# A change to a kernel

A Trainium2 kernel in raw Bass for eight cores. Each change is traced through the code before it is run; then its result is given, and at the end why.

## The inputs

From the reference program:

~~~python
kernel_name = 'mk_seq_postln_d1_jaxref_1024_b1b399'
~~~

The reference program's inputs, by name, type and shape, before any split over the cores:

~~~text
L0_attn_x: float32 [4, 4096, 1024]
L0_attn_ln1_g: float32 [1024]
L0_attn_ln1_b: float32 [1024]
L0_attn_wq: float32 [1024, 1024]
L0_attn_wk: float32 [1024, 1024]
L0_attn_wv: float32 [1024, 1024]
L0_attn_wo: float32 [1024, 1024]
L0_attn_bo: float32 [1024]
L0_attn_ln2_g: float32 [1024]
L0_attn_ln2_b: float32 [1024]
L0_attn_w_ff1: float32 [1024, 4096]
L0_attn_b_ff1: float32 [4096]
L0_attn_w_ff2: float32 [4096, 1024]
L0_attn_b_ff2: float32 [1024]
L0_attn_w_d: float32 [1024, 1024]
L0_attn_b_d: float32 [1024]
L0_ffn_w_gate: int32 [3072, 1024]
L0_ffn_w_up: int32 [3072, 1024]
L0_ffn_w_down: int32 [1024, 3072]
~~~

## The kernel

This version passes the check below. Parts that the changes do not touch are left out, as marked.

~~~python
import numpy as np
import ml_dtypes
from contextlib import ExitStack
import concourse.bass as bass
import concourse.mybir as mybir
from concourse.bass_utils import run_bass_kernel_spmd
F32 = mybir.dt.float32
BF16 = mybir.dt.bfloat16
I32 = mybir.dt.int32
AF = mybir.ActivationFunctionType
ALU = mybir.AluOpType
AX = mybir.AxisListType
BF = ml_dtypes.bfloat16
D = 1024
N = 4096
NOWN = 2048
EPS = 1e-5
S127 = float(np.float32(1.0 / 127.0))
KB = 1024
RSQ = float(0x5f3759df - 0x400000 - 2 ** 31)
class Signal:
    def __init__(self, nc, es, name, events, step=1):
        self.name = name
        self.sem = es.enter_context(nc.semaphore(name))
        self.step = step
        self.events = list(events)
        self.value = {k: step * (n + 1) for n, k in enumerate(self.events)}
# ... lines 28 to 32 left out
    def at(self, event):
        return self, self.value[event]
# ... lines 35 to 38 left out
    def wait_ge(self, sig, value):
        if self.passed.get(sig.name, 0) < value:
            self.passed[sig.name] = value
            self.e.wait_ge(sig.sem, value)
def build_nc():
    nc = bass.Bass("TRN2", target_bir_lowering=False)
    es = ExitStack()
# ... lines 46 to 53 left out
    wg_d = nc.dram_tensor("wgT", [3 * 128, 8192], BF16, kind="ExternalInput")
    wu_d = nc.dram_tensor("wuT", [3 * 128, 8192], BF16, kind="ExternalInput")
    wn_d = nc.dram_tensor("wdT", [3 * 128, 8192], BF16, kind="ExternalInput")
# ... lines 57 to 61 left out
    def at(name, cols, dtype, off):
        return nc.alloc_sbuf_tensor_at(name, [128, cols], dtype, offset=base + off)
    oR, oT, oS3, oS4, oS0, oS1, oS2, oG, oXA, oBI, oM = [
        k * KB for k in (0, 64, 96, 112, 128, 144, 160, 176, 192, 200, 204)]
    R = at("R", 16384, F32, oR)
    T = at("T", 16384, BF16, oT)
# ... lines 68 to 71 left out
    QT = at("QT", 16384, BF16, oS3)
    xsA = at("xsA", 8192, F32, oS3)
    xsB = at("xsB", 2048, F32, oS2 + 8 * KB)
    S = {k: at("S%d" % k, 8192, BF16, o)
         for k, o in ((0, oS0), (1, oS1), (2, oS2), (3, oS3), (4, oS4))}
    HT = [at("HT%d" % k, 4096, BF16, oG + 8 * KB * k) for k in range(2)]
    CT = at("CT", 2048, BF16, oXA)
    xh2 = at("xh2", 8192, BF16, oS0)
    GB = [at("GB%d" % k, 4096, BF16, oG + 8 * KB * k) for k in range(2)]
    qn = at("qn", 2048, BF16, oXA)
    Sbc = at("Sbc", 1024, F32, oXA + 4 * KB)
    xsD = at("xsD", 2048, F32, oXA)
    acc = at("acc", 1024, F32, oBI)
    BI = at("BI", 1024, F32, oBI)
    x2b = at("x2b", 3072, BF16, oS2)
# ... lines 87 to 92 stand in the diff
    qs = at("qs", 32, F32, oM + 1344)
    iv = at("iv", 16, F32, oM + 1472)
# ... lines 95 to 103 stand in the diff
    G1, G2, B2, BF1, B1, CEPS = 0, 8, 16, 24, 56, 64
    lcol = lambda L, k: ln[:, 24 * (L % 8) + k:24 * (L % 8) + k + 1]
    MU, VAR, NM, RS, SH, TMP = 12, 13, 14, 15, 16, 17
# ... lines 107 to 123 left out
    wk4 = S[0][:, :].rearrange("p (q c n) -> p q c n", q=4, c=8)
    gs = lambda c, hf: T[:, c * 2048 + hf * 1024:c * 2048 + hf * 1024 + 512]
    rrow = lambda i: R[:, i * 1024:(i + 1) * 1024]
    xd = lambda i: xsD[:, (i % 2) * 1024:(i % 2 + 1) * 1024]
    x2b_of = lambda i: x2b[:, (i % 3) * 1024:(i % 3 + 1) * 1024]
    x2T_of = lambda i: x2T[:, (i % 3) * 1024:(i % 3 + 1) * 1024]
# ... lines 130 to 135 stand in the diff
    qpair = lambda i: 1 if i < 28 else i % 2
    def gpair(g, c):
# ... lines 138 to 157 left out
    spair, wpair = {}, {}
    pk = 16
    for n in range(12):
        for t in range(4):
            pk += 1
            spair[n, t] = pk % 2
    for s in range(18):
        if s < 16:
            pk += 1
            spair[12 + s // 4, s % 4] = pk % 2
# ... lines 168 to 184 stand in the diff
        return Signal(nc, es, "d_" + name, events, 16)
    d_pv, d_ones, d_bo, d_bf2, d_bd = [dsig(k) for k in ("pv", "ones", "bo", "bf2", "bd")]
    d_xa = [dsig("xa%d" % k, (k, k + 8)) for k in range(8)]
    d_xb = [dsig("xb%d" % k, range(16 + k, 32, 2)) for k in range(2)]
    d_wk = [dsig("wk%d" % k) for k in range(4)]
# ... lines 190 to 198 stand in the diff
        [dsig("qt%d" % k, (26 + k,)) for k in range(2, 6)]
# ... lines 200 to 211 stand in the diff
    v_ht = sig("v_ht", [(j, c) for j in range(9) for c in range(4, 8)])
    v_hs = sig("v_hs", [(u, f) for u in range(3, 8) for f in range(4)])
# ... lines 214 to 217 left out
    v_gs = sig("v_gs", [(c, hf) for hf in range(2) for c in range(8)])
    v_bw = sig("v_bw", (0,))
# ... lines 220 to 236 stand in the diff
    a_ga = sig("a_ga", range(3))
# ... lines 238 to 244 stand in the diff
    a_ge = sig("a_ge", [(n, hc) for n in range(16) for hc in range(8)])
# ... lines 246 to 256 stand in the diff
    p_g = sig("p_g", [(g, c) for g in range(3) for c in range(8)])
    p_on = sig("p_on", (0,))
    p_gl = sig("p_gl", [(c, hf) for hf in range(2) for c in range(8)])
    p_bw = sig("p_bw", (0,))
    p_cx = sig("p_cx", range(4))
# ... lines 262 to 271 stand in the diff
        if u == 0:
# ... lines 273 to 280 left out
    def tensor_program(e):
        pe = Engine(e)
        free = {}
        def take(*banks):
            for b in banks:
                if b in free:
                    pe.wait_ge(*free[b])
        trb = [0]
        def transpose_tile(j):
            for hb in range(2):
# ... lines 291 to 296 left out
                for k in range(4):
                    c = 4 * hb + k
                    mm = e.transpose(pb[:, k * 128:(k + 1) * 128],
# ... lines 300 to 303 left out
        def k_quarter(i, q):
# ... lines 305 to 308 left out
            for c in range(8):
                pe.wait_ge(*ht_ready(i, c))
                mm = e.matmul(bank(b)[:, 0:256], htc(i, c), wk4[:, q, c, :],
# ... lines 312 to 431 left out
        def second(n, tile, ws, wt):
            pr = spair[n, tile]
            take(2 * pr, 2 * pr + 1)
            pe.wait_ge(*w_in(wt))
            for hc in range(8):
                pe.wait_ge(*(a_ge.at((n, hc)) if n < 16 else v_g.at((n - 16, hc))))
                for hf in range(2):
                    mm = e.matmul(
                        P[pr][:, hf * 512:(hf + 1) * 512],
                        GB[n % 2][:, hc * 512 + tile * 128:hc * 512 + tile * 128 + 128],
                        S[ws][:, hc * 1024 + hf * 512:hc * 1024 + hf * 512 + 512],
                        start=(hc == 0), stop=(hc == 7))
            mm.then_inc(*p_s((n, tile)))
            free[2 * pr] = free[2 * pr + 1] = v_r.at((n, tile))
        def wd_tile(i):
# ... lines 447 to 450 left out
            for c in range(8):
                for hf in range(2):
                    mm = e.matmul(
# ... lines 454 to 459 left out
        def gated(n, hc, sw, wt, done, freed):
            t = n % 4
            b = frot[fk[0] % 4]
            fk[0] += 1
            take(b)
            pe.wait_ge(*w_in(wt))
            for j in range(4 * t, 4 * t + 4):
                pe.wait_ge(*d_row[j].at("x3"))
            for c in range(8):
                mm = e.matmul(
                    bank(b), S[sw][:, c * 1024 + hc * 128:c * 1024 + hc * 128 + 128],
                    T[:, c * 2048 + t * 512:c * 2048 + t * 512 + 512],
# ... lines 472 to 487 stand in the diff
        k_quarter(0, 0)
# ... lines 489 to 513 left out
        for i in range(28, 32):
            q_tile(i)
            if i == 29:
# ... lines 517 to 519 left out
                for hf in range(2):
                    mm = e.matmul(P[2][:, hf * 512:(hf + 1) * 512], ones[:, :],
# ... lines 522 to 540 left out
        for hc in range(8):
            ff1(0, hc)
        for n in range(12):
            for hc in range(8):
                ff1(n + 1, hc)
            for tile in range(4):
                second(n, tile, s_f2[n // 4], "f2_%d" % (n // 4))
        for s in range(20):
            if s < 16:
                second(12 + s // 4, s % 4, s_f2[3], "f2_3")
            for k in range(2):
# ... lines 552 to 573 stand in the diff
            if L < 8:
                return
            if L - 8 < 32:
                ve.wait_ge(*a_rs.at(L - 8))
            elif L - 8 < 48:
                ve.wait_ge(*a_xh.at(L - 8 - 32))
            elif L - 8 < 64:
                ve.wait_ge(*a_xr.at(L - 8 - 48))
            else:
                ve.wait_ge(*a_y.at(L - 8 - 64))
        def ln_stats(L, src):
            o = 24 * (L % 8)
            ln_slot_free(L)
            e.bn_stats(ln[:, o:o + 6], src[:, 0:512])
            e.bn_stats(ln[:, o + 6:o + 12], src[:, 512:1024]).then_inc(*v_bn(L))
            ve.wait_ge(*v_bn.at(L))
            e.bn_aggr(ln[:, o + 12:o + 14], ln[:, o:o + 12]).then_inc(*v_ag(L))
        def newton(L):
            mu, v, h, y, z, sh = [lcol(L, k) for k in (MU, VAR, NM, RS, TMP, SH)]
            hi, yi = h.bitcast(I32), y.bitcast(I32)
            ve.wait_ge(*v_ag.at(L))
            e.tensor_scalar(h, v, EPS, 0.5, ALU.add, ALU.mult).then_inc(*v_nt((L, 0)))
            ve.wait_ge(*v_nt.at((L, 0)))
            e.tensor_scalar(yi, hi, 1, None, ALU.logical_shift_right).then_inc(*v_nt((L, 1)))
            ve.wait_ge(*v_nt.at((L, 1)))
            e.tensor_scalar(yi, yi, -1.0, RSQ, ALU.mult, ALU.add).then_inc(*v_nt((L, 2)))
            for k in range(3):
                ve.wait_ge(*v_nt.at((L, 2 + 2 * k)))
                e.tensor_scalar(z, y, h, y, ALU.mult, ALU.mult).then_inc(*v_nt((L, 3 + 2 * k)))
                ve.wait_ge(*v_nt.at((L, 3 + 2 * k)))
                e.tensor_scalar(y, z, -1.5, y, ALU.add, ALU.mult).then_inc(*v_nt((L, 4 + 2 * k)))
            ve.wait_ge(*v_nt.at((L, 8)))
            e.tensor_scalar(sh, mu, y, -1.0, ALU.mult, ALU.mult).then_inc(*v_nt((L, 9)))
# ... lines 607 to 693 left out
        def cw(h):
# ... lines 695 to 698 left out
            e.tensor_scalar(S[1][:, m * 1024:(m + 1) * 1024], P[cwpair[h][1]][:, :],
                            iv[:, m:m + 1], None, ALU.mult).then_inc(*v_cw(m))
        def neg_mean(L):
            ve.wait_ge(*v_ag.at(L))
            e.tensor_scalar(lcol(L, NM), lcol(L, MU), -1.0, None, ALU.mult).then_inc(*v_nm(L))
        def attn_ln(i):
            ve.wait_ge(*p_o.at(i))
            ve.wait_ge(*g_bo.at(i))
            e.tensor_tensor(rrow(i), P[opair(i)][:, :], rrow(i), ALU.add).then_inc(*v_o(i))
# ... lines 708 to 713 stand in the diff
            ve.wait_ge(*p_s.at((n, tile)))
            if n < 4:
                ve.wait_ge(*g_b2.at(i))
            elif 16 <= n < 20:
# ... lines 718 to 728 stand in the diff
            ve.wait_ge(*a_x2.at(i))
            e.tensor_tensor(rrow(i), P[wpair[i]][:, :], xd(i), ALU.add).then_inc(*v_u(i))
            ve.wait_ge(*v_u.at(i))
            ln_stats(48 + i, rrow(i))
            if i < 14:
                newton(48 + i)
        fk = [8]
        def gate_up(n, hc, b):
            dst = GB[n % 2][:, hc * 512:(hc + 1) * 512]
            src = dst if n == 0 else slh(8 * n + hc)
            ve.wait_ge(*a_si.at((n, hc)))
            ve.wait_ge(*p_up.at((n, hc)))
            if n > 0:
                ve.wait_ge(*p_s.at((16 + n - 2, 3)))
            e.scalar_tensor_tensor(dst, src, S127 * S127, bank(b),
                                   ALU.mult, ALU.mult).then_inc(*v_g((n, hc)))
        def last_tile():
            r15 = rrow(15)
# ... lines 747 to 754 stand in the diff
            ve.wait_ge(*v_lb.at(3))
            o = 24 * (78 % 8)
            e.bn_aggr(ln[:, o + 12:o + 14], l4[:, 0:24]).then_inc(*v_ag(78))
            r = rrow(14)[:, 0:512]
            ve.wait_ge(*a_t.at("sh"))
            e.tensor_scalar(r, r, l4[:, 28:29], l4[:, 29:30],
                            ALU.mult, ALU.add).then_inc(*v_end(14))
            ve.wait_ge(*a_rs.at(78))
            for k in range(2):
                r = r15[:, k * 512:(k + 1) * 512]
                e.tensor_scalar(r, r, lcol(78, MU), lcol(78, RS),
                                ALU.subtract, ALU.mult).then_inc(*v_end("y%d" % k))
# ... lines 767 to 832 left out
        for s in range(20):
            if s < 16:
                second(12 + s // 4, s % 4)
            else:
                for k in range(2):
                    gate_up(0, 2 * (s - 16) + k, frot[fk[0] % 4])
                    fk[0] += 1
                if s in (17, 18):
# ... lines 841 to 863 stand in the diff
            ac.wait_ge(*v_ag.at(L))
            ac.wait_ge(*d_pv.at(0))
            e.activation(lcol(L, TMP), lcol(L, VAR), AF.Ln,
                         bias=pcol(CEPS, 0)).then_inc(*a_ln(L))
            ac.wait_ge(*a_ln.at(L))
            e.activation(lcol(L, RS), lcol(L, TMP), AF.Exp, scale=-0.5).then_inc(*a_rs(L))
        def shift(L):
            ac.wait_ge(*a_rs.at(L))
            ac.wait_ge(*v_nm.at(L))
            e.activation(lcol(L, SH), lcol(L, NM), AF.Identity,
                         scale=lcol(L, RS)).then_inc(*a_sh(L))
# ... lines 875 to 890 left out
        def exp_quarter(i, q):
# ... lines 892 to 894 left out
            e.activation(er(i)[:, q * 256:(q + 1) * 256], bank(b)[:, 0:256], AF.Exp,
                         scale=0.25).then_inc(*a_ex((i, q)))
# ... lines 897 to 902 left out
        def g_first(c):
            ac.wait_ge(*p_g.at((0, c)))
            e.activation(Ga[:, c * 1024:(c + 1) * 1024], P[gpair(0, c)][:, :], AF.Identity,
                         scale=pcol(G1, c)).then_inc(*a_ga(c))
# ... lines 907 to 938 left out
        def scale_h2(k, c):
# ... lines 940 to 942 left out
            e.activation(r, r, AF.Identity, bias=pcol(B2, c),
                         scale=pcol(G2, c)).then_inc(*a_h2((k, c)))
# ... lines 945 to 961 left out
        def x3_act(i):
# ... lines 963 to 966 left out
            e.activation(x3b_of(i), rrow(i), AF.Identity, bias=lcol(L, SH),
                         scale=lcol(L, RS)).then_inc(*a_x3(i))
            ac.wait_ge(*a_x3.at(i))
            e.activation(rrow(i), rrow(i), AF.Identity, bias=lcol(L, SH),
                         scale=lcol(L, RS)).then_inc(*a_xr(i))
        def silu(n, hc, b):
            ac.wait_ge(*p_gt.at((n, hc)))
            if n == 0:
                ac.wait_ge(*p_s.at((14, 3)))
                dst = GB[0][:, hc * 512:(hc + 1) * 512]
            else:
                dst = slh(8 * n + hc)
                if 8 * n + hc >= 10:
# ... lines 980 to 989 stand in the diff
                ac.wait_ge(*a_sh.at(L))
            e.activation(rrow(i), rrow(i), AF.Identity, bias=lcol(L, SH),
                         scale=lcol(L, RS)).then_inc(*a_y(i))
# ... lines 993 to 999 stand in the diff
            e.activation(junk[:, :], r, AF.Square, bias=nm, accum_out=s2).then_inc(*a_t("sq"))
            ac.wait_ge(*a_t.at("sq"))
            e.activation(lv, s2, AF.Ln, bias=pcol(CEPS, 0),
                         scale=1.0 / 1024.0).then_inc(*a_t("lv"))
            ac.wait_ge(*a_t.at("lv"))
            e.activation(rs, lv, AF.Exp, scale=-0.5).then_inc(*a_t("rs"))
            ac.wait_ge(*a_t.at("rs"))
            e.activation(sh, nm, AF.Identity, scale=rs).then_inc(*a_t("sh"))
        def last_tile():
            L = 78
            ac.wait_ge(*v_ag.at(L))
            e.activation(lcol(L, TMP), lcol(L, VAR), AF.Ln,
                         bias=pcol(CEPS, 0)).then_inc(*a_ln(L))
            ac.wait_ge(*a_ln.at(L))
            e.activation(lcol(L, RS), lcol(L, TMP), AF.Exp, scale=-0.5).then_inc(*a_rs(L))
            r = rrow(14)[:, 512:1024]
            ac.wait_ge(*a_t.at("sh"))
            e.activation(r, r, AF.Identity, bias=l4[:, 29:30],
                         scale=l4[:, 28:29]).then_inc(*a_t("y"))
            ac.wait_ge(*a_t.at("y"))
            e.dma_start(y_d[14 * 128:15 * 128, 512:1024], r).then_inc(*d_y2(0))
# ... lines 1021 to 1062 left out
        for hc in range(8):
# ... lines 1064 to 1070 left out
        for s in range(20):
# ... lines 1072 to 1078 left out
            elif s < 16:
                for k in range(2):
                    silu(0, 2 * (s - 12) + k, frot[fk[0] % 4])
# ... lines 1082 to 1096 stand in the diff
        gp = Engine(e)
        summed = [0]
        def sums(upto, i):
            while summed[0] < upto:
                k = summed[0]
                gp.wait_ge(*exps(i))
                gp.wait_ge(*exps(k))
                if k == 0:
                    e.tensor_copy(acc[:, :], er(0)).then_inc(*g_ac(0))
                else:
                    gp.wait_ge(*g_ac.at(k - 1))
                    e.tensor_tensor(acc[:, :], acc[:, :], er(k), ALU.add).then_inc(*g_ac(k))
                summed[0] += 1
        def add_bo(i):
            gp.wait_ge(*d_row[i].at("xc"))
            gp.wait_ge(*d_bo.at(0))
            e.tensor_tensor(rrow(i), rrow(i), BI[:, :], ALU.add).then_inc(*g_bo(i))
        def add_bff2(i):
            gp.wait_ge(*d_bf2.at(0))
            gp.wait_ge(*a_xh.at(i))
            e.tensor_tensor(rrow(i), rrow(i), BI[:, :], ALU.add).then_inc(*g_b2(i))
        def add_bd(i):
            gp.wait_ge(*d_xd[i % 2].at(i))
            gp.wait_ge(*d_bd.at(0))
# ... lines 1121 to 1126 stand in the diff
            e.dma_start(S[0][:, q * 2048:(q + 1) * 2048],
                        wk_d[:, q * 2048:(q + 1) * 2048]).then_inc(*d_wk[q](0))
        gp.wait_ge(*x_turn(15).at(15))
        load(1, wq_d, 0, "wq")
        for i in range(12, 32):
            sums(min(2 * (i - 11), i + 1), i)
        gp.wait_ge(*p_k.at(31))
        load(0, wv_d, 0, "wv")
        gp.wait_ge(*p_g.at((2, 7)))
        gp.wait_ge(*v_xn.at(31))
# ... lines 1137 to 1160 left out
        gp.wait_ge(*p_f1.at((7, 7)))
        load(3, f2_d, 3, "f2_3")
        gp.wait_ge(*p_s.at((7, 3)))
        load(4, wd_d, 0, "wd")
        gp.wait_ge(*p_f1.at((11, 7)))
        load(0, wg_d, 0, "wg0")
        for i in range(12):
            add_bd(i)
        gp.wait_ge(*p_f1.at((15, 7)))
        load(1, wu_d, 0, "wu0")
        for i in range(12, 16):
# ... lines 1172 to 1177 stand in the diff
            e.dma_start(xs(j), x_d[j * 128:(j + 1) * 128, :]).then_inc(*x_in(j)(j))
        def turn_x(j):
            u, t4 = j // 4, j % 4
            dst = HT[u % 2][:, :].rearrange("p (c n) -> p c n", c=8)[:, :, t4 * 128:(t4 + 1) * 128]
            sp.wait_ge(*v_xn.at(j))
            sp.wait_ge(*ht_done(u - 2))
            e.dma_start_transpose(dst, xh(j)).then_inc(*x_turn(j)(j))
        def turn_q(i):
            i0 = i - 16
            dst = QT[:, :].rearrange("p (m n) -> p m n", m=8)[:, :, i0 * 128:(i0 + 1) * 128]
# ... lines 1188 to 1198 left out
        def turn_x2(i):
            sp.wait_ge(*a_x2.at(i))
            if i >= 3:
                sp.wait_ge(*p_w.at(i - 3))
            else:
                sp.wait_ge(*p_s.at((11, 3)))
            e.dma_start_transpose(x2T_of(i).rearrange("p (c n) -> p c n", c=8),
                                  x2b_of(i)).then_inc(*d_x2[i % 3](i))
        def turn_x3(i):
# ... lines 1208 to 1215 stand in the diff
        load_x(0)
        load_x(1)
        sp.wait_ge(*x_in(0).at(0))
        load_x(2)
        for j in (3, 4, 5):
            sp.wait_ge(*d_wk[j - 3].at(0))
            load_x(j)
        sp.wait_ge(*x_in(4).at(4))
        load_x(6)
        sp.wait_ge(*d_wk[3].at(0))
# ... lines 1226 to 1263 left out
        sp.wait_ge(*g_b2.at(15))
# ... lines 1265 to 1267 left out
        for s in range(20):
# ... lines 1269 to 1271 left out
                turn_x3(s - 4)
# ... lines 1273 to 1291 stand in the diff
            sp.wait_ge(*v_end.at("y%d" % k))
            e.dma_start(y_d[15 * 128:16 * 128, k * 512:(k + 1) * 512],
                        rrow(15)[:, k * 512:(k + 1) * 512]).then_inc(*d_y((15, k)))
        sp.wait_ge(*d_y.at((15, 1)))
        sp.wait_ge(*d_y2.at(0))
        sp.wait_ge(*d_y3.at(0))
# ... lines 1298 to 1336 left out
    for core in range(8):
# ... lines 1338 to 1349 left out
    for core in range(8):
# ... lines 1351 to 1353 left out
~~~

## The check

Each version is built for the chip and then run in the instruction-level simulator with its race detector on. The run must end, and the outputs must be finite and agree with the reference within bounds. A version can fail by a data race, a semaphore race, a deadlock, NaN or inf, wrong values, a read of memory that it has not written, or a refusal by the build. The simulator fills memory that was never written with NaN and refuses most reads of bytes that still belong to an earlier tile.

## Change 1, to the kernel above

~~~diff
--- before.py
+++ after.py
@@ -87,6 +87,15 @@
     x2T = at("x2T", 3072, BF16, oS2 + 6 * KB)
     x3b = at("x3b", 2048, BF16, oS2 + 12 * KB)
     junk = at("junk", 1024, BF16, oS2)
+    TX = at("TX", 6144, BF16, oS2)
+    TY = at("TY", 4096, BF16, oS3 + 8 * KB)
+    qc = at("qc", 1024, F32, oS2 + 12 * KB)
+    ED = at("ED", 1024, F32, oS0)
+    CC = at("CC", 1024, F32, oS0 + 4 * KB)
+    WX = at("WX", 6144, BF16, oXA)
+    WG = [at("WG%d" % k, 4096, BF16, o) for k, o in enumerate((oS4, oS1))]
+    WU = [at("WU%d" % k, 4096, BF16, o + 8 * KB) for k, o in enumerate((oS4, oS1))]
+    WN = [at("WN%d" % k, 4096, BF16, o) for k, o in enumerate((oS0 + 8 * KB, oS3))]
     pv = at("pv", 130, F32, oM)
     b1b = at("b1b", 8, BF16, oM + 544)
     ln = at("ln", 192, F32, oM + 576)
@@ -95,9 +104,10 @@
     l4 = at("l4", 30, F32, oM + 1344)
     ones = at("ones", 128, F32, oM + 1536)
     sl = at("sl", 1024, BF16, oM + 1536)
-    P = [es.enter_context(nc.psum_tensor("P%d" % k, [128, 1024], F32)) for k in range(4)]
-    def bank(b):
-        return P[b // 2][:, (b % 2) * 512:(b % 2) * 512 + 512]
+    PS = es.enter_context(nc.psum_tensor("PS", [128, 4096], F32))
+    P = [PS[:, k * 1024:(k + 1) * 1024] for k in range(4)]
+    def bank(b, k=1):
+        return PS[:, b * 512:(b + k) * 512]
     ident = pv[:, 66:130].bitcast(BF16)
     b1col = lambda c: b1b[:, c:c + 1]
     pcol = lambda o, c: pv[:, o + c:o + c + 1]
@@ -130,6 +140,39 @@
     x3b_of = lambda i: x3b[:, (i % 2) * 1024:(i % 2 + 1) * 1024]
     slh = lambda k: sl[:, (k % 2) * 512:(k % 2) * 512 + 512]
     Tcol = lambda i: T[:, :].rearrange("p (c n) -> p c n", c=8)[:, :, i * 128:(i + 1) * 128]
+    UNITS = [(k, k // 4, k % 4) for k in range(8)]
+    PRODS = [(k, q, m) for k in range(8) for q in range(2) for m in range(2)]
+    bM1, bM3, bM4, bM5, bM2, bM7, bM6 = 2, 3, 4, 5, 6, 6, 7
+    def tok(p, j, l):
+        o = p * 1024 + l * 512
+        return T[:, :].rearrange("p (c n) -> p c n", c=8)[:, 4 * j:4 * j + 4, o:o + 512]
+    def tsum(p, x):
+        s = TX[:, (x - 1) * 2048:x * 2048] if p == 0 or x == 2 else \
+            TY[:, (x // 2) * 2048:(x // 2 + 1) * 2048]
+        return s.rearrange("p (c n) -> p c n", c=4)
+    def wblk(k, m, q, i, j):
+        o = i * 256 + q * 128
+        return (WG, WU)[m][k % 2][:, :].rearrange("p (c n) -> p c n", c=8)[
+            :, 4 * j:4 * j + 4, o:o + 128]
+    def wsum(m, q, x):
+        o = ((q * 2 + m) * 3 + x - 1) * 512
+        return WX[:, o:o + 512].rearrange("p (c n) -> p c n", c=4)
+    def gview(k):
+        return GB[k % 2][:, :].rearrange("p (i q l n) -> p i q l n", i=2, q=2, l=2)
+    def gtile(k, hc, t):
+        i, l = hc // 2, t // 4
+        return gview(k)[:, i, hc % 2, l ^ i, (t % 4) * 128:(t % 4) * 128 + 128]
+    two = lambda a: a.rearrange("p (x n) -> p x n", x=2)
+    TAIL = [4, 5, 0, 1, 2, 3, 6]
+    LASTB = (7, 4, 0, 1)
+    tpair = {4: 5, 5: 0, 0: 2, 1: 5, 2: 0, 3: 2, 6: 5}
+    def fillers(k, q, m):
+        n = 4 * q // 2 + m
+        if k == 0:
+            return [("b", 19, n)], []
+        if k == 7:
+            return [("u", 6, n)], []
+        return [("u", k - 1, 2 * n)], [("u", k - 1, 2 * n + 1)]
     KQ = [(0, 0), (1, 0), (0, 1), (1, 1), (2, 0), (2, 1), (0, 2), (1, 2), (2, 2),
           (3, 0), (3, 1), (3, 2), (0, 3), (1, 3), (2, 3), (3, 3)]
     kpair = lambda i: i % 2 if i < 8 or i >= 28 else (3 if 11 <= i < 16 and i % 2 == 1 else 0)
@@ -168,17 +211,14 @@
         if s >= 2:
             pk += 1
             wpair[s - 2] = pk % 2
-    for n in range(12):
+    for n in range(4):
         for t in range(4):
             pk += 1
-            spair[16 + n, t] = pk % 2
+            spair[16 + n, t] = pk % 2 if n < 3 else 0
     arot, frot = [6, 7, 4, 5, 0, 1], [4, 5, 6, 7]
     fbank = lambda n, hc: arot[hc % 6] if n == 0 else frot[hc % 4]
     s_f1 = [2, 3, 0, 1]
     s_f2 = [1, 4, 2, 3]
-    s_g = [0, 4, 1]
-    s_u = [1, 2, 3]
-    s_n = [3, 0, 4]
     def sig(name, events):
         return Signal(nc, es, name, events)
     def dsig(name, events=(0,)):
@@ -190,9 +230,10 @@
     d_S = [dsig("S%d" % k, ev) for k, ev in enumerate((
         ("wv", "f1_2", "wg0"), ("wq", "f2_0", "f1_3", "wu0"), ("wo", "f1_0", "f2_2"),
         ("f1_1", "f2_3", "wn0"), ("f2_1", "wd")))]
-    d_U = [dsig("U%d" % k, ev) for k, ev in enumerate((
-        ("wn1",), ("wg2",), ("wu1",), ("wu2",), ("wg1", "wn2")))]
-    w_in = lambda name: [d for d in d_S + d_U if name in d.value][0].at(name)
+    w_in = lambda name: [d for d in d_S if name in d.value][0].at(name)
+    d_ug = [dsig("ug%d" % b, range(b, 8, 2)) for b in range(2)]
+    d_uu = [dsig("uu%d" % b, range(b, 8, 2)) for b in range(2)]
+    d_un = [dsig("un%d" % b, range(b, 8, 2)) for b in range(2)]
     d_xu = {k: dsig("xu%d" % k, (8 + k,)) for k in (2, 3)}
     d_xt = [dsig("xt%d" % k, range(12 + k, 32, 4)) for k in range(4)]
     d_qt = [dsig("qt%d" % k, range(16 + k, 28, 2)) for k in range(2)] + \
@@ -200,12 +241,13 @@
     d_row = [dsig("row%d" % i, ("xc", "h2", "x3")) for i in range(16)]
     d_xd = [dsig("xd%d" % k, range(k, 16, 2)) for k in range(2)]
     d_x2 = [dsig("x2t%d" % k, range(k, 16, 3)) for k in range(3)]
-    d_y = dsig("y", list(range(14)) + [(15, 0), (15, 1)])
+    d_y = dsig("y", list(range(8)) + [8 + t for t in TAIL[:6]] + [(15, 0), (15, 1)])
     d_y2, d_y3 = dsig("y2"), dsig("y3")
     x_in = lambda j: (d_xa[j % 8] if j < 16 else d_xb[j % 2])
     x_turn = lambda j: (d_xt[j % 4] if j >= 12 else d_xu[j % 4])
     q_turn = lambda i: (d_qt[i % 2] if i < 28 else d_qt[i - 26])
-    LNS = list(range(79))
+    LTAIL = [72 + t for t in TAIL[:6]]
+    LNS = list(range(72)) + LTAIL + [78]
     v_bn, v_ag = sig("v_bn", LNS), sig("v_ag", LNS)
     v_xn = sig("v_xn", range(32))
     v_b1 = sig("v_b1", (0,))
@@ -220,17 +262,24 @@
     v_ct = sig("v_ct", range(8))
     v_cw = sig("v_cw", (1, 3, 5, 7))
     v_o = sig("v_o", range(16))
-    v_nm = sig("v_nm", list(range(32, 48)) + list(range(72, 78)))
+    v_nm = sig("v_nm", list(range(32, 48)) + LTAIL)
     v_h2 = sig("v_h2", range(4, 8))
-    v_r = sig("v_r", [(n, t) for n in range(28) for t in range(4) if (n, t) != (27, 3)])
+    v_r = sig("v_r", [(n, t) for n in range(19) for t in range(4)] +
+              [f[1:] if f[0] == "b" else f for u in PRODS for fs in fillers(*u) for f in fs] +
+              [("u", 7, t) for t in TAIL])
+    p_s_order = v_r.events
     v_u = sig("v_u", range(16))
-    v_nt = sig("v_nt", [(L, k) for L in list(range(48, 72)) for k in range(10)])
-    v_g = sig("v_g", [(n, hc) for n in range(12) for hc in range(8)])
+    v_nt = sig("v_nt", [(L, k) for L in range(48, 64) for k in range(10)])
+    v_g = sig("v_g", [(n, hc) for n in range(4) for hc in range(8)])
+    v_m = sig("v_m", [u + (x,) for u in PRODS for x in "DCSF"])
+    v_y = sig("v_y", (0,))
+    v_t = sig("v_t", [(0, x) for x in (1, 2, 3, 12, 21)] + [(1, x) for x in (1, 3, 21, 2, 12)])
+    v_nb = sig("v_nb", [(b, x) for b in range(2) for x in range(13)])
     v_end = sig("v_end", [14, "y0", "y1"])
     v_lt = sig("v_lt", range(4))
     v_lb = sig("v_lb", range(4))
-    a_ln, a_rs = sig("a_ln", list(range(48)) + list(range(72, 79))), \
-        sig("a_rs", list(range(48)) + list(range(72, 79)))
+    a_ln, a_rs = sig("a_ln", list(range(48)) + LTAIL + [78]), \
+        sig("a_rs", list(range(48)) + LTAIL + [78])
     a_ht = sig("a_ht", [(j, c) for j in range(9) for c in range(4)] +
                [(j, c) for j in (9, 10, 11) for c in range(8)])
     a_ex = sig("a_ex", KQ + list(range(4, 32)))
@@ -238,7 +287,7 @@
     a_qe = sig("a_qe", range(16, 32))
     a_sb = sig("a_sb", (0,))
     a_cw = sig("a_cw", (0, 2, 4, 6))
-    a_sh = sig("a_sh", list(range(32, 48)) + list(range(72, 78)))
+    a_sh = sig("a_sh", list(range(32, 48)) + LTAIL)
     a_xh = sig("a_xh", range(16))
     a_h2 = sig("a_h2", [(0, c) for c in range(8)] + [(1, c) for c in range(4)] +
                [(k, c) for k in (2, 3) for c in range(8)])
@@ -246,11 +295,17 @@
     a_x2 = sig("a_x2", range(16))
     a_x3 = sig("a_x3", range(16))
     a_xr = sig("a_xr", range(16))
-    a_si = sig("a_si", [(n, hc) for n in range(12) for hc in range(8)])
-    a_y = sig("a_y", range(14))
+    a_si = sig("a_si", [(n, hc) for n in range(4) for hc in range(8)])
+    a_q = sig("a_q", PRODS)
+    a_m = sig("a_m", [(k, q, x) for k in range(8) for q in range(2) for x in range(2)])
+    a_y = sig("a_y", list(range(8)) + [8 + t for t in TAIL[:6]])
     a_t = sig("a_t", ["nm", "sq", "lv", "rs", "sh", "y"])
     g_ac = sig("g_ac", range(32))
     g_bo, g_b2, g_xd = sig("g_bo", range(16)), sig("g_b2", range(16)), sig("g_xd", range(16))
+    g_ws = sig("g_ws", PRODS)
+    g_w = sig("g_w", PRODS)
+    g_m = sig("g_m", [(k, q, x) for k in range(8) for q in range(2) for x in range(2)
+                      if (k, q, x) != (7, 1, 1)])
     p_tt = sig("p_tt", [(j, hb) for j in range(10) for hb in range(2)])
     p_kq, p_k = sig("p_kq", KQ), sig("p_k", range(4, 32))
     p_q = sig("p_q", range(16, 32))
@@ -262,10 +317,11 @@
     p_cw = sig("p_cw", range(8))
     p_o = sig("p_o", range(16))
     p_f1 = sig("p_f1", [(n, hc) for n in range(16) for hc in range(8)])
-    p_s = sig("p_s", [(n, t) for n in range(28) for t in range(4) if (n, t) != (27, 3)])
+    p_s = sig("p_s", p_s_order)
     p_w = sig("p_w", range(16))
-    p_gt = sig("p_gt", [(n, hc) for n in range(12) for hc in range(8)])
-    p_up = sig("p_up", [(n, hc) for n in range(12) for hc in range(8)])
+    p_gt = sig("p_gt", [(n, hc) for n in range(4) for hc in range(8)])
+    p_up = sig("p_up", [(n, hc) for n in range(4) for hc in range(8)])
+    p_m = sig("p_m", [u + (x,) for u in PRODS for x in "Q136"])
     p_lt = sig("p_lt", range(4))
     exps = lambda j: a_ex.at((j, 3) if j < 4 else j)
     def ht_done(u):
@@ -472,16 +528,77 @@
                     start=(c == 0), stop=(c == 7))
             mm.then_inc(*done((n, hc)))
             free[b] = freed.at((n, hc))
+        def prod(b, lhs, rhs, start=True, stop=True):
+            for c in range(4):
+                mm = e.matmul(bank(b), lhs[:, c, :], rhs[:, c, :],
+                              start=start and c == 0, stop=stop and c == 3)
+            return mm
+        def down(f):
+            if f[0] == "b":
+                second(f[1], f[2], 3, "wn0")
+                return
+            k, t = f[1], f[2]
+            take(0, 1)
+            pe.wait_ge(*d_un[k % 2].at(k))
+            hidden_ready(k)
+            for hc in range(4):
+                for hf in range(2):
+                    mm = e.matmul(bank(hf), gtile(k, hc, t),
+                                  WN[k % 2][:, hc * 1024 + hf * 512:hc * 1024 + hf * 512 + 512],
+                                  start=(hc == 0), stop=(hc == 3))
+            mm.then_inc(*p_s(f))
+            free[0] = free[1] = v_r.at(f)
+        def quad(k, q, m):
+            p, u = k // 4, (k, q, m)
+            A = lambda i, j: wblk(k, m, q, i, j)
+            behind3, behind6 = fillers(k, q, m)
+            pe.wait_ge(*g_w.at(u))
+            take(bM5)
+            prod(bM5, wsum(m, q, 3), tok(p, 1, 1))
+            take(bM2)
+            prod(bM2, wsum(m, q, 2), tok(p, 0, 0)).then_inc(*p_m(u + ("Q",)))
+            take(bM4)
+            pe.wait_ge(*v_t.at((p, 21)))
+            prod(bM4, A(1, 1), tok(p, 1, 0))
+            take(bM1)
+            pe.wait_ge(*v_t.at((p, 1)))
+            prod(bM1, wsum(m, q, 1), tsum(p, 1)).then_inc(*p_m(u + ("1",)))
+            take(bM3)
+            pe.wait_ge(*v_t.at((p, 12)))
+            prod(bM3, A(0, 0), tok(p, 0, 1)).then_inc(*p_m(u + ("3",)))
+            for f in behind3:
+                down(f)
+            take(bM6)
+            pe.wait_ge(*a_q.at(u))
+            pe.wait_ge(*v_t.at((p, 3)))
+            prod(bM7, A(0, 1), tsum(p, 3))
+            pe.wait_ge(*v_t.at((p, 2)))
+            prod(bM6, A(1, 0), tsum(p, 2)).then_inc(*p_m(u + ("6",)))
+            for f in behind6:
+                down(f)
+            free[bM5] = a_q.at(u)
+            free[bM4] = v_m.at(u + ("C",))
+            free[bM1] = free[bM3] = v_m.at(u + ("S",))
+            free[bM7] = free[bM6] = v_m.at(u + ("F",))
+        def hidden_ready(k):
+            pe.wait_ge(*(g_m.at((k, 1, 1)) if k < 7 else v_y.at(0)))
+        def tail_half(k, t, b, first, last):
+            pe.wait_ge(*d_un[k % 2].at(k))
+            hidden_ready(k)
+            for hc in range(4):
+                for hf in range(2):
+                    mm = e.matmul(bank(b + hf), gtile(k, hc, t),
+                                  WN[k % 2][:, hc * 1024 + hf * 512:hc * 1024 + hf * 512 + 512],
+                                  start=first and hc == 0, stop=last and hc == 3)
+            return mm
         def last_tile():
-            for k in range(4):
-                b = 4 + k
+            for k, b in enumerate(LASTB):
                 take(b)
-                pe.wait_ge(*w_in("wn2"))
-                for hc in range(8):
-                    pe.wait_ge(*v_g.at((11, hc)))
+                for j in range(8):
+                    u, hc = 6 + j // 4, j % 4
                     w = hc * 1024 + k * 256
-                    mm = e.matmul(bank(b)[:, 0:256], GB[1][:, hc * 512 + 384:hc * 512 + 512],
-                                  S[s_n[2]][:, w:w + 256], start=(hc == 0), stop=(hc == 7))
+                    mm = e.matmul(bank(b)[:, 0:256], gtile(u, hc, 7), WN[u % 2][:, w:w + 256],
+                                  start=(j == 0), stop=(j == 7))
                 mm.then_inc(*p_lt(k))
         transpose_tile(0)
         transpose_tile(1)
@@ -552,22 +669,33 @@
                 if s < 12:
                     ff1(13 + s // 4, 2 * (s % 4) + k)
                 elif s < 16:
-                    gated(0, 2 * (s - 12) + k, s_g[0], "wg0", p_gt, a_si)
+                    gated(0, 2 * (s - 12) + k, 0, "wg0", p_gt, a_si)
                 else:
-                    gated(0, 2 * (s - 16) + k, s_u[0], "wu0", p_up, v_g)
+                    gated(0, 2 * (s - 16) + k, 1, "wu0", p_up, v_g)
             if 2 <= s < 18:
                 wd_tile(s - 2)
-        for n in range(12):
-            if n < 11:
-                r = (n + 1) // 4
-                for hc in range(8):
-                    gated(n + 1, hc, s_g[r], "wg%d" % r, p_gt, a_si)
-                    gated(n + 1, hc, s_u[r], "wu%d" % r, p_up, v_g)
+        for n in range(3):
+            for hc in range(8):
+                gated(n + 1, hc, 0, "wg0", p_gt, a_si)
+                gated(n + 1, hc, 1, "wu0", p_up, v_g)
             for tile in range(4):
-                if n == 11 and tile == 3:
-                    last_tile()
-                else:
-                    second(16 + n, tile, s_n[n // 4], "wn%d" % (n // 4))
+                second(16 + n, tile, 3, "wn0")
+        for u in PRODS:
+            quad(*u)
+        for t in TAIL[:2]:
+            b = tpair[t]
+            take(b, b + 1)
+            tail_half(6, t, b, True, False)
+        for t in TAIL:
+            b = tpair[t]
+            if t == 6:
+                take(b, b + 1)
+                tail_half(6, t, b, True, False)
+            elif t < 4:
+                take(b, b + 1)
+            tail_half(7, t, b, t < 4, True).then_inc(*p_s(("u", 7, t)))
+            free[b] = free[b + 1] = v_r.at(("u", 7, t))
+        last_tile()
     def vector_program(e):
         ve = Engine(e)
         def ln_slot_free(L):
@@ -708,6 +836,91 @@
             ve.wait_ge(*v_o.at(i))
             ln_stats(32 + i, rrow(i))
             neg_mean(32 + i)
+        def down(f):
+            if f[0] == "b":
+                second(f[1], f[2])
+                return
+            k, t = f[1], f[2]
+            i, b = 8 * (k // 4) + t, tpair[t] if k == 7 else 0
+            ve.wait_ge(*p_s.at(f))
+            if k in (0, 4):
+                ve.wait_ge(*v_r.at((16 + i // 4, i % 4)))
+            elif k == 7 and t >= 4:
+                ve.wait_ge(*v_r.at(("u", 5, t)))
+            else:
+                ve.wait_ge(*v_r.at(("u", k - 1, t)))
+            if (k, t) == (7, 6):
+                e.scalar_tensor_tensor(rrow(i), bank(b, 2), S127 * S127, rrow(i), ALU.mult,
+                                       ALU.add, accum_out=l4[:, 24:25]).then_inc(*v_r(f))
+            else:
+                e.scalar_tensor_tensor(rrow(i), bank(b, 2), S127 * S127, rrow(i), ALU.mult,
+                                       ALU.add).then_inc(*v_r(f))
+        def quad(k, q, m):
+            u = (k, q, m)
+            behind3, behind6 = fillers(k, q, m)
+            ve.wait_ge(*p_m.at(u + ("1",)))
+            ve.wait_ge(*a_q.at(u))
+            if m:
+                ve.wait_ge(*a_m.at((k, q, 1)))
+            elif (k, q) != (0, 0):
+                ve.wait_ge(*g_m.at((k - 1 + q, 1 - q, 1)))
+            e.tensor_tensor(ED[:, 0:512], bank(bM4), qc[:, 0:512], ALU.subtract)
+            e.tensor_tensor(ED[:, 512:1024], bank(bM1), qc[:, 512:1024],
+                            ALU.subtract).then_inc(*v_m(u + ("D",)))
+            ve.wait_ge(*p_m.at(u + ("3",)))
+            if m:
+                ve.wait_ge(*a_m.at((k, q, 0)))
+            elif (k, q) != (0, 0):
+                ve.wait_ge(*g_m.at((k - 1 + q, 1 - q, 0)))
+            e.tensor_tensor(CC[:, :], bank(bM3, 2), qc[:, :], ALU.add).then_inc(*v_m(u + ("C",)))
+            ve.wait_ge(*v_m.at(u + ("D",)))
+            e.tensor_tensor(ED[:, :], ED[:, :], bank(bM1, 2), ALU.add).then_inc(*v_m(u + ("S",)))
+            for f in behind3:
+                down(f)
+            ve.wait_ge(*p_m.at(u + ("6",)))
+            ve.wait_ge(*v_m.at(u + ("S",)))
+            e.tensor_tensor(ED[:, :], ED[:, :], bank(bM7, 2), ALU.add).then_inc(*v_m(u + ("F",)))
+            if u == (7, 1, 1):
+                gv = gview(7)[:, :, 1, 0, :]
+                ve.wait_ge(*v_m.at(u + ("F",)))
+                e.tensor_tensor(gv, gv, two(ED[:, :]), ALU.mult).then_inc(*v_y(0))
+            for f in behind6:
+                down(f)
+        def token_sum(p, x):
+            B = lambda j, l: tok(p, j, l)
+            out, in0, in1, op = {
+                1: (tsum(p, 1), B(0, 0), B(1, 1), ALU.add),
+                2: (tsum(p, 2), B(0, 0), B(0, 1), ALU.add),
+                3: (tsum(p, 3), B(1, 0), B(1, 1), ALU.add),
+                12: (B(0, 1), B(0, 1), B(1, 1), ALU.subtract),
+                21: (B(1, 0), B(1, 0), B(0, 0), ALU.subtract)}[x]
+            e.tensor_tensor(out, in0, in1, op).then_inc(*v_t((p, x)))
+        def newton4(g):
+            o = 96 * g
+            cols = ln[:, o:o + 96].rearrange("p (t s) -> p t s", t=4)
+            mu, v, h, y, z, sh = [cols[:, :, k] for k in (MU, VAR, NM, RS, TMP, SH)]
+            step = [0]
+            def ready():
+                ve.wait_ge(*v_nb.at((g, step[0])))
+                step[0] += 1
+            ve.wait_ge(*v_ag.at(67 + 4 * g))
+            e.tensor_scalar(h, v, EPS, 0.5, ALU.add, ALU.mult).then_inc(*v_nb((g, 0)))
+            ready()
+            e.tensor_scalar(y.bitcast(I32), h.bitcast(I32), 1, None,
+                            ALU.logical_shift_right).then_inc(*v_nb((g, 1)))
+            ready()
+            e.tensor_scalar(y.bitcast(I32), y.bitcast(I32), -1.0, RSQ,
+                            ALU.mult, ALU.add).then_inc(*v_nb((g, 2)))
+            for r in range(3):
+                ready()
+                e.tensor_tensor(z, y, h, ALU.mult).then_inc(*v_nb((g, 3 + 3 * r)))
+                ready()
+                e.tensor_tensor(z, z, y, ALU.mult).then_inc(*v_nb((g, 4 + 3 * r)))
+                ready()
+                e.scalar_tensor_tensor(y, z, -1.5, y, ALU.add,
+                                       ALU.mult).then_inc(*v_nb((g, 5 + 3 * r)))
+            ready()
+            e.scalar_tensor_tensor(sh, mu, -1.0, y, ALU.mult, ALU.mult).then_inc(*v_nb((g, 12)))
         def second(n, tile):
             i = 4 * (n % 4) + tile
             src = P[spair[n, tile]][:, :]
@@ -718,11 +931,7 @@
                 ve.wait_ge(*a_xr.at(i))
             else:
                 ve.wait_ge(*v_r.at((n - 4, tile)))
-            if (n, tile) == (27, 2):
-                e.scalar_tensor_tensor(rrow(i), src, 1.0, rrow(i), ALU.mult, ALU.add,
-                                       accum_out=l4[:, 24:25]).then_inc(*v_r((n, tile)))
-            else:
-                e.tensor_tensor(rrow(i), rrow(i), src, ALU.add).then_inc(*v_r((n, tile)))
+            e.tensor_tensor(rrow(i), rrow(i), src, ALU.add).then_inc(*v_r((n, tile)))
         def w_out(i):
             ve.wait_ge(*p_w.at(i))
             ve.wait_ge(*g_xd.at(i))
@@ -747,8 +956,9 @@
             for k in range(4):
                 r = r15[:, k * 256:(k + 1) * 256]
                 ve.wait_ge(*p_lt.at(k))
-                ve.wait_ge(*v_r.at((23, 3)))
-                e.tensor_tensor(r, r, bank(4 + k)[:, 0:256], ALU.add).then_inc(*v_lt(k))
+                ve.wait_ge(*v_r.at(("u", 5, 7)))
+                e.scalar_tensor_tensor(r, bank(LASTB[k])[:, 0:256], S127 * S127, r,
+                                       ALU.mult, ALU.add).then_inc(*v_lt(k))
                 ve.wait_ge(*v_lt.at(k))
                 e.bn_stats(l4[:, 6 * k:6 * k + 6], r).then_inc(*v_lb(k))
             ln_slot_free(78)
@@ -841,23 +1051,43 @@
                     newton(48 + s - 3)
             if 2 <= s < 18:
                 w_out(s - 2)
-        for n in range(12):
-            if n < 11:
-                for hc in range(8):
-                    gate_up(n + 1, hc, frot[(2 * hc + 1) % 4])
-                    if n in (9, 10) and hc < 4:
-                        newton(64 + 4 * (n - 9) + hc)
+        for n in range(3):
+            for hc in range(8):
+                gate_up(n + 1, hc, frot[(2 * hc + 1) % 4])
+                if n == 1 and hc == 3:
+                    ve.wait_ge(*p_up.at((1, 7)))
+                    ve.wait_ge(*p_w.at(15))
+                    ve.wait_ge(*d_row[14].at("x3"))
+                    ve.wait_ge(*d_row[15].at("x3"))
+                    for x in (1, 2, 3, 12, 21):
+                        token_sum(0, x)
             for tile in range(4):
-                i = 4 * (n % 4) + tile
-                if n == 11 and tile == 3:
-                    last_tile()
-                    continue
                 second(16 + n, tile)
-                if n >= 8 and i < 14:
-                    ve.wait_ge(*v_r.at((16 + n, tile)))
-                    ln_stats(64 + i, rrow(i))
-                    if i >= 8:
-                        neg_mean(64 + i)
+        for k, q, m in PRODS:
+            quad(k, q, m)
+            n = 2 * q + m
+            if k == 2 and n:
+                ve.wait_ge(*p_up.at((3, 7)))
+                ve.wait_ge(*p_s.at((19, 3)))
+                token_sum(1, (1, 3, 21)[n - 1])
+            if k == 3 and n == 3:
+                ve.wait_ge(*p_m.at((3, 1, 1, "6")))
+                token_sum(1, 2)
+                token_sum(1, 12)
+            if k in (5, 6):
+                i = 4 * (k - 5) + n
+                ve.wait_ge(*v_r.at(("u", 3, i)))
+                ln_stats(64 + i, rrow(i))
+                if n == 3:
+                    newton4(k - 5)
+        for t in TAIL:
+            down(("u", 7, t))
+            if t < 6:
+                L = 72 + t
+                ve.wait_ge(*v_r.at(("u", 7, t)))
+                ln_stats(L, rrow(8 + t))
+                neg_mean(L)
+        last_tile()
     def scalar_program(e):
         ac = Engine(e)
         def rstd(L):
@@ -980,10 +1210,29 @@
                     k = 8 * n + hc - 2
                     ac.wait_ge(*v_g.at((k // 8, k % 8)))
             e.activation(dst, bank(b), AF.Silu, scale=S127).then_inc(*a_si((n, hc)))
+        def quad(k, q, m):
+            u = (k, q, m)
+            ac.wait_ge(*p_m.at(u + ("Q",)))
+            if u != (0, 0, 0):
+                before = PRODS[PRODS.index(u) - 1]
+                ac.wait_ge(*v_m.at(before + ("C",)))
+            else:
+                ac.wait_ge(*d_row[15].at("x3"))
+            e.activation(qc[:, :], bank(bM5, 2), AF.Identity).then_inc(*a_q(u))
+            if m:
+                return
+            gv = gview(k)[:, :, q]
+            ac.wait_ge(*v_m.at(u + ("C",)))
+            ac.wait_ge(*p_s.at(("u", k - 2, 7) if k >= 2 else (18 + k, 3)))
+            e.activation(gv[:, :, 1, :], two(CC[:, :]), AF.Silu,
+                         scale=S127).then_inc(*a_m((k, q, 0)))
+            ac.wait_ge(*v_m.at(u + ("F",)))
+            e.activation(gv[:, :, 0, :], two(ED[:, :]), AF.Silu,
+                         scale=S127).then_inc(*a_m((k, q, 1)))
         def norm_out(i):
             L = 64 + i
             if i < 8:
-                ac.wait_ge(*v_nt.at((L, 9)))
+                ac.wait_ge(*v_nb.at((i // 4, 12)))
             else:
                 rstd(L)
                 shift(L)
@@ -993,7 +1242,7 @@
         def stats_14():
             r = rrow(14)
             s1, nm, s2, lv, rs, sh = [l4[:, 24 + k:25 + k] for k in range(6)]
-            ac.wait_ge(*v_r.at((27, 2)))
+            ac.wait_ge(*v_r.at(("u", 7, 6)))
             e.activation(nm, s1, AF.Identity, scale=-1.0 / 1024.0).then_inc(*a_t("nm"))
             ac.wait_ge(*a_t.at("nm"))
             ac.wait_ge(*d_row[15].at("x3"))
@@ -1082,15 +1331,15 @@
                     fk[0] += 1
             if s in (17, 18):
                 x3_act(s - 3)
-        for n in range(12):
-            if n < 11:
-                for hc in range(8):
-                    silu(n + 1, hc, frot[(2 * hc) % 4])
-                    if n in (9, 10) and 1 <= hc <= 4:
-                        norm_out(4 * (n - 9) + hc - 1)
-            if n >= 10:
-                for tile in range(4 if n == 10 else 2):
-                    norm_out(4 * (n - 8) + tile)
+        for n in range(3):
+            for hc in range(8):
+                silu(n + 1, hc, frot[(2 * hc) % 4])
+        for k, q, m in PRODS:
+            quad(k, q, m)
+            if k in (6, 7):
+                norm_out(4 * (k - 6) + 2 * q + m)
+        for t in TAIL[:6]:
+            norm_out(8 + t)
         stats_14()
         last_tile()
     def gpsimd_program(e):
@@ -1121,6 +1370,23 @@
             e.tensor_tensor(xd(i), xd(i), BI[:, :], ALU.add).then_inc(*g_xd(i))
         def load(slot, src, row, name):
             e.dma_start(S[slot][:, :], src[row * 128:(row + 1) * 128, :]).then_inc(*d_S[slot](name))
+        def hidden(k, q, x):
+            gv = gview(k)[:, :, q, 1 - x, :]
+            gp.wait_ge(*a_m.at((k, q, x)))
+            gp.wait_ge(*v_m.at((k, q, 1, "CF"[x])))
+            e.tensor_tensor(gv, gv, two((CC, ED)[x][:, :]), ALU.mult).then_inc(*g_m((k, q, x)))
+        def weight_sums(k, q, m):
+            u = (k, q, m)
+            A = lambda i, j: wblk(k, m, q, i, j)
+            gp.wait_ge(*(d_ug, d_uu)[m][k % 2].at(k))
+            if k:
+                gp.wait_ge(*p_m.at((k - 1, q, m, "1")))
+            e.tensor_tensor(wsum(m, q, 3), A(0, 0), A(0, 1), ALU.add)
+            e.tensor_tensor(wsum(m, q, 2), A(1, 0), A(1, 1), ALU.add)
+            e.tensor_tensor(wsum(m, q, 1), A(0, 0), A(1, 1), ALU.add).then_inc(*g_ws(u))
+            gp.wait_ge(*g_ws.at(u))
+            e.tensor_tensor(A(0, 1), A(0, 1), A(1, 1), ALU.subtract)
+            e.tensor_tensor(A(1, 0), A(1, 0), A(0, 0), ALU.subtract).then_inc(*g_w(u))
         for q in range(4):
             if q:
                 gp.wait_ge(*x_in(q).at(q))
@@ -1172,6 +1438,17 @@
             add_bd(i)
         gp.wait_ge(*p_s.at((15, 3)))
         load(3, wn_d, 0, "wn0")
+        gp.wait_ge(*v_u.at(15))
+        for u in PRODS[:4]:
+            weight_sums(*u)
+        for k in range(8):
+            for q in range(2):
+                hidden(k, q, 0)
+                if (k, q) != (7, 1):
+                    hidden(k, q, 1)
+                if k < 7:
+                    weight_sums(k + 1, q, 0)
+                    weight_sums(k + 1, q, 1)
     def sync_program(e):
         sp = Engine(e)
         def load_x(j):
@@ -1208,8 +1485,16 @@
             sp.wait_ge(*a_x3.at(i))
             sp.wait_ge(*p_f1.at((12 + i // 4, 7)))
             e.dma_start_transpose(Tcol(i), x3b_of(i)).then_inc(*d_row[i]("x3"))
-        def load(slot, src, row, name):
-            e.dma_start(S[slot][:, :], src[row * 128:(row + 1) * 128, :]).then_inc(*d_U[slot](name))
+        def load_gate_up(k):
+            r, h = 1 + (k % 4) // 2, 512 * (k % 2)
+            for src, dst, done in ((wg_d, WG, d_ug), (wu_d, WU, d_uu)):
+                rows = src[r * 128:(r + 1) * 128, :].rearrange("p (c n) -> p c n", c=8)
+                e.dma_start(dst[k % 2][:, :].rearrange("p (c n) -> p c n", c=8),
+                            rows[:, :, h:h + 512]).then_inc(*done[k % 2](k))
+        def load_down(k):
+            r, h = 1 + (k % 4) // 2, 4096 * (k % 2)
+            e.dma_start(WN[k % 2][:, :],
+                        wn_d[r * 128:(r + 1) * 128, h:h + 4096]).then_inc(*d_un[k % 2](k))
         def store(i):
             sp.wait_ge(*a_y.at(i))
             e.dma_start(y_d[i * 128:(i + 1) * 128, :], rrow(i)).then_inc(*d_y(i))
@@ -1273,19 +1558,21 @@
             if 2 <= s < 16:
                 load_xd(s)
         sp.wait_ge(*p_w.at(15))
-        load(4, wg_d, 1, "wg1")
-        sp.wait_ge(*d_row[14].at("x3"))
-        sp.wait_ge(*d_row[15].at("x3"))
-        load(2, wu_d, 1, "wu1")
+        load_gate_up(0)
         sp.wait_ge(*p_up.at((3, 7)))
-        load(0, wn_d, 1, "wn1")
-        load(1, wg_d, 2, "wg2")
-        sp.wait_ge(*p_s.at((19, 3)))
-        load(3, wu_d, 2, "wu2")
-        sp.wait_ge(*p_up.at((7, 7)))
-        load(4, wn_d, 2, "wn2")
-        for i in range(14):
-            store(i)
+        load_gate_up(1)
+        load_down(0)
+        for k in range(7):
+            sp.wait_ge(*p_s.at(("u", k - 1, 7) if k else (19, 3)))
+            load_down(k + 1)
+            if k < 6:
+                sp.wait_ge(*p_m.at((k, 1, 1, "6")))
+                load_gate_up(k + 2)
+            if k >= 5:
+                for i in range(4 * (k - 5), 4 * (k - 4)):
+                    store(i)
+        for t in TAIL[:6]:
+            store(8 + t)
         sp.wait_ge(*v_end.at(14))
         e.dma_start(y_d[14 * 128:15 * 128, 0:512], rrow(14)[:, 0:512]).then_inc(*d_y3(0))
         for k in range(2):
~~~

### Trace

1. Hunks in order.
   - Buffers: TX, TY, qc, ED, CC, WX, WG/WU/WN are laid over oS0 to oS4, oXA and oBI.
   - PSUM becomes one tensor PS; `bank(b, k)` may span two banks.
   - Views `tok`, `tsum`, `wblk`, `wsum`, `gview`, and the lists UNITS, PRODS, TAIL and fillers are new.
   - `spair` is cut to n<4. Signals change: d_ug/d_uu/d_un replace d_U; v_m, v_t, v_nb, v_y, a_q, a_m, g_ws, g_w, g_m and p_m are new.
   - PE gets `quad`, `down`, `tail_half` and a new last tile.
   - DVE gets `quad`, `token_sum`, `newton4`. ACT gets `quad`. GpSimd gets `hidden` and `weight_sums`. SP gets half-size loads.

2. Is the seven-product algebra right? qc takes banks 5,6 = M5,M2. ED becomes M4-M5 and M1-M2. CC = banks 3,4 + qc = M3+M5 and M4+M2, which are C01 and C10. ED plus banks 2,3 gives M1+M4-M5 and M1-M2+M3; plus banks 6,7 (M7,M6) gives C00 and C11. The operands `wsum` 1,2,3, `tsum` 1,2,3, A01-A11, A10-A00, B01-B11 and B10-B00 fit these formulas. Slot `l ^ i` puts C00/C11 in slot 0 and C01/C10 in slot 1, as `two(ED)` and `two(CC)` store them. The algebra closes.

3. Do the overlays meet live bytes?
   - WG0/WU0 lie on S4 and load after `p_w.at(15)`.
   - WG1/WU1 lie on S1 and WN0 on the upper half of S0; both load after `p_up.at((3, 7))`.
   - WN1 on S3 loads after `p_s` (19,3). TY is S3's other 8 KiB and is written after the same event.
   - WX is 12 KiB from 192 to 204 KiB, over xsD and BI; `v_u.at(15)` follows the last `add_bd` and `w_out`.
   - TX covers x2b/x2T, and its writer waits `p_w` 15. qc covers x3b, and ACT waits `d_row[15]` x3.
   Closed.

4. Does token_sum change T under a reader? Pass p=0 touches tokens 0 to 1023, t=0,1 of `gated`; DVE waits `p_up.at((1, 7))`. Sums 1,2,3 read B01 and B10 before 12 and 21 overwrite them. Pass p=1 waits `p_up` (3,7); its TX write at x=2 waits `p_m` (3,1,1,"6"), the last p=0 reader. PE waits the matching `v_t`. Closed.

5. PSUM banks in a quad: M7 reuses bank 6 of M2 after `a_q.at(u)`. The next unit takes bank 5 on a_q, 4 on C, 2 and 3 on S, 6 and 7 on F. DVE emits D,C,S,F in that order, matching v_m. Fillers use banks 0,1 freed by v_r. The two-bank reads start after "3" or "6", when PE writes elsewhere. Closed.

6. Weight reuse: `weight_sums(k+1,q,m)` waits `p_m((k,q,m,"1"))`, after which wsum 3, 2 and 1 have all been read. `load_gate_up(k+2)` waits `p_m` (k,1,1,"6"). `load_down(k+1)` waits `p_s` ("u",k-1,7): k=1 gives ("u",0,7), k=6 gives ("u",5,7), and both exist. Closed.

7. Ordering and slots: fillers give (19,0..3) at k=0, then u0 to u5 with eight tiles each for k=1 to 6, and u6 tiles 0 to 3 at k=7. p_s and v_r share that list. `newton4` uses v_nb 0 to 12: three, nine, then one. Slot 78%8=6 waits a_y(6). SP stores at k=5 wait a_y 0 to 3, issued by ACT in k=6, whose gate/up data is already queued. No cycle appears.

8. Who orders PE's hidden reads? For k<7, `hidden_ready` waits `g_m.at((k, 1, 1))`; g_m counts in GpSimd order, so all four multiplies of that unit are covered. For k=7 it waits `v_y.at(0)` alone. `g_m` leaves out (7,1,1), but GpSimd still runs `hidden(7,1,0)`, because only x=1 is guarded by `if (k, q) != (7, 1)`.

9. Is hidden(7,1,0) ordered before v_y through DVE? It rewrites `gview(7)[:, :, 1, 1, :]` in place and increments g_m, its last event (31st of 31). It starts after `a_m` (7,1,0) and `v_m` (7,1,1,"C").
   - DVE's waits in quad(7,1,1) are p_m "1","3","6", a_q, a_m, v_m D,S,F, and p_s/v_r for the filler; with m=1 the branches take a_m, not g_m.
   - The last DVE wait on g_m is in quad(7,1,0): `g_m.at((k - 1 + q, 1 - q, x))` = (7,0,1) and (7,0,0).
   - So v_y says nothing about g_m (7,1,0).

10. Does PE read those bytes, and does another wait help? `tail_half(7, 4, ...)` has l=1. For hc=1 (i=0, q=1) the slot is 1^0=1, exactly GpSimd's output. For t=0 and hc=3 (i=1, q=1, l=0) the slot is 0^1=1 as well. Its waits are d_un, v_y and bank frees on v_r, v_m or a_q. None of these follows the GpSimd multiply, and the last g_w on PE, for (7,1,1), is issued by GpSimd before hidden(7,0,0). The Trainium skill's overview says engines run in parallel and synchronize only through semaphores, so the GpSimd write and the PE read are unordered.

11. Could timing hide it? After C, DVE still performs S, a filler, F and the final multiply, so GpSimd may well finish first and the values may be right. That is luck of duration; no semaphore carries it. A detector that follows semaphores reports it on any schedule.

12. Weighing: overlays, banks, token and weight reuse, tile order and the algebra close. The one open access is PE's read of gview(7) slot 1, q=1, against GpSimd's in-place product, since `hidden_ready(7)` replaces the g_m wait by v_y. The forecast is a data race near the end of the run, with a pass possible only if the detector judges by timing.

Verdict before the run: it fails with a data race (chance of passing: 19 in 100).

### Result

The version failed with a data race.

~~~text
RaceCondition: Single-core race (core 0)
READ(GB1_62) without proper synchronization with prior op WRITE(GB1_62) which is Pool instruction #294, but this READ is only synchronized with Pool instructions through #293.
Prior Instruction I-11818 :  PL TensorTensor out=[dt.bfloat16@GB1_62_set+1536:[[4096, 128], [2048, 2], [1, 512]]] in=[dt.bfloat16@GB1_62_set+1536:[[4096, 128], [2048, 2], [1, 512]], dt.float32@CC_76_set:[[1024, 128], [1, 1024]]] op=AluOpType.mult  update:S[g_m]++1
Current Instruction I-7492 :  PE Matmult out=[dt.float32@PS_set+2560:[[4096, 128], [1, 512]]] in=[dt.bfloat16@WN1_83_set+1024:[[4096, 128], [1, 512]], dt.bfloat16@GB1_62_set+1536:[[4096, 128], [1, 128]]] start_tensor_calc=False stop_tensor_calc=False tile_size=(128, 128) tile_position=(0, 0) 
~~~

## Trying a fix

Steps 8 to 10 found this. Pool #294 is `hidden(7, 1, 0)`, writing GB1+1536; PE's read is t=4, hc=1 into bank 5 (PS+2560), known ordered only through #293. `hidden_ready(7)` must wait for its g_m count besides `v_y`.

~~~diff
--- before.py
+++ after.py
@@ -582,5 +582,7 @@
             free[bM7] = free[bM6] = v_m.at(u + ("F",))
         def hidden_ready(k):
-            pe.wait_ge(*(g_m.at((k, 1, 1)) if k < 7 else v_y.at(0)))
+            pe.wait_ge(*g_m.at((k, 1, 1 if k < 7 else 0)))
+            if k == 7:
+                pe.wait_ge(*v_y.at(0))
         def tail_half(k, t, b, first, last):
             pe.wait_ge(*d_un[k % 2].at(k))
~~~

Event (7,1,0) is the 31st and last of g_m, so PE's wait covers every Pool product; `v_y` still covers the DVE product. GpSimd needs only a_m (7,1,0) and v_m (7,1,1,"C") there, neither behind the tail, so no cycle appears. `last_tile` inherits both waits in PE order. Tail banks, row updates and LN slots recount cleanly; left is a numeric or ordering fault in the short stretch the run never reached. Chance of passing: 88 in 100.

The patched version passed the check.

The first run's message names this write and this read, and the patched run shows that waiting for (7,1,0) closes the pair; the patched version was not run on a chip. It cures the fault and adds hardly more order than needed: PE first reads that slot at hc=1 of `tail_half(7, 4, ...)`, the first unit-7 tile, and the wait stands just before that tile's hc=0. The split of the last multiply between GpSimd and DVE stays. A DVE wait for g_m (7,1,0) before the multiply that increments `v_y` would order PE's read too, through `v_y`; it was not tried.

## Why change 1 failed

The rule is the Trainium skill's overview's: engines synchronize only through semaphores, and unsynced access to the same memory is a real hazard.

Before the change, DVE alone formed the products, in `gate_up`, and the old `last_tile` waited for `v_g.at((11, hc))` before each read, so one engine's count covered every byte. Once two engines share the last unit's products, the reader must be ordered after each, by its own wait or through another engine's. A chip could therefore read unmultiplied gate values (not run).

The trace in hindsight. The trace's forecast was right, and steps 8 to 10 decided it: they name the write, the read and the missing wait.

Step 5 is false where it says "The two-bank reads start after "3" or "6"". ACT's `bank(bM5, 2)` into qc starts after p_m "Q", and `down` reads `bank(b, 2)` after p_s. Before PE's wait for `a_q`, its later products go to banks 4, 2 and 3 and, for the fillers behind "3", to banks 0 and 1; the wait gates bank 6, and bank 5 is freed by `a_q`, so no fault follows.

Step 3 closes without tracing ED and CC.

The result settles step 11's doubt: the checker reported the pair.

To carry over. When a multi-engine product is split so that one engine takes over the final piece, list every engine that still writes the shared buffer and check that the reader's wait covers each one, directly or through another engine's wait.
